# A change to a kernel

A Trainium2 kernel in raw Bass. Each change is traced through the code before it is run; then its result is given, and at the end why.

## The inputs

From the reference program:

~~~python
kernel_name = 'mk_recurrent_d1_jaxref_r4_8a5df0'
~~~

The reference program's inputs, by name, type and shape:

~~~text
L0_attn_hidden_states: float32 [8, 512, 512]
L0_attn_Wqkv_w: float32 [4096, 512]
L0_attn_Wqkv_b: float32 [4096]
L0_attn_lambda_q1: float32 [128]
L0_attn_lambda_k1: float32 [128]
L0_attn_lambda_q2: float32 [128]
L0_attn_lambda_k2: float32 [128]
L0_attn_subln_w: float32 [256]
L0_attn_out_w: float32 [512, 2048]
L0_attn_out_b: float32 [512]
L0_ffn_weight: float32 [512, 512]
L0_ffn_bias: float32 [512]
~~~

## The kernel

This version passes the check below. Parts that the changes do not touch are left out, as marked.

~~~python
import math
from collections import namedtuple
from contextlib import ExitStack
import concourse.bass as bass
from concourse import mybir
F32 = mybir.dt.float32
F16 = mybir.dt.float16
BF16 = mybir.dt.bfloat16
I32 = mybir.dt.int32
ALU = mybir.AluOpType
ACT = mybir.ActivationFunctionType
AX = mybir.AxisListType
MAX_REDUCE = bass.bass_isa.ReduceOp.max
P = 128
B, S, HID = 8, 512, 512
NT = S // P
NC = HID // P
G = 4
CH = 4096
D = 128
E = 2 * D
QC, KC, VC = 0, 16, 24
OC = 16
STEPS = 8
NS = G * STEPS
LAYER = 1
LAMBDA_INIT = 0.8 - 0.6 * math.exp(-0.3 * LAYER)
EPS = 1e-5
HID_ROOT = math.sqrt(HID) * 1.001
EXP_MASK = 0x7F800000
X_SCALE = 16.0
ON_SCALE = 2.0 ** 11
# ... lines 33 to 81 stand in the diff
    n = hi = v = ffn = 0
    rows = []
    for b in range(-1, B):
        steps = schedule(b > 0, b < B - 1) if b >= 0 else [PROLOGUE]
        for step in steps:
            row = []
            for kind, g, j in step:
                gate = 4 * b + j
# ... lines 90 to 97 left out
FIRST, PLAN, FILLS = plan()
assert len(FIRST) % 2 == 0
END = [Fill("out", 0, k, FILLS + k - (NT - 2), 0, 0, 0, 0, (B - 1) * NT + k) for k in (NT - 2, NT - 1)]
NSTEPS = B * NS
def place(n):
    return n // NS, n % NS // STEPS, n % STEPS, (n % STEPS // 2 + 1) * P
def fill_of(kind, b, g, j):
    rows = [FIRST, *PLAN]
    lo = max(0, b * NS + 1 - (NS // 4 if g == 0 and kind in ("q", "k", "v", "xT") else 0) - (2 if kind == "xT" else 0))
    for row in rows[lo:lo + NS + NS // 4]:
        for f in row:
            if (f.kind, f.g, f.j) == (kind, g, j):
                return f.n
    raise KeyError((kind, b, g, j))
# ... lines 112 to 124 left out
def build(nc, x_d, wqkv_d, bqkv_d, lq1_d, lk1_d, lq2_d, lk2_d, sub_d, ow_d, ob_d, fw_d, fb_d, out_d):
    x_v = x_d.rearrange("b (k p) h -> b p k h", p=P)
    out_v = out_d.rearrange("b (k p) h -> b p k h", p=P)
    ctx = ExitStack()
    with ctx:
        def sb(name, shape, dt):
            return ctx.enter_context(nc.sbuf_tensor(name, shape, dt))
        def sem(name):
            return ctx.enter_context(nc.semaphore(name))
# ... lines 134 to 136 left out
        xT = sb("xT", [P, 2, NC, S], F16)
# ... lines 138 to 140 left out
        qkv16 = qkv[:].bitcast(F16).rearrange("p (u n) -> p u n", u=2)
        qT = [qkv16[:, u, 0:4096].rearrange("p (s c t) -> p s c t", s=2, c=4) for u in range(2)]
        kT = [qkv16[:, u, 4096:6144].rearrange("p (s c t) -> p s c t", s=2, c=2) for u in range(2)]
        vv = [qkv16[:, u, 6144:8192].rearrange("p (s k e) -> p s k e", s=2, k=NT) for u in range(2)]
        xin = sb("xin", [P, NT, HID], F32)
        aq = sb("aq", [P, NT, HID], BF16)
# ... lines 147 to 160 stand in the diff
        vbias = sb("vbias", [P, G, E], F32)
        obias = sb("obias", [P, HID], F32)
        fbias = sb("fbias", [P, HID], F32)
# ... lines 164 to 170 stand in the diff
        scl = sb("scl", [P, G, 8], F32)
        bsc = sb("bsc", [P, G, 8], F32)
        ssc = sb("ssc", [P, 16], F32)
        small = sb("small", [P, 64], F32)
        neglam, sigma, cout = small[:, 0:1], small[:, 1:2], small[:, 2:3]
        eg = small[:, 4:8]
        subs = small[:, 8:10]
        minushalf = small[:, 10:11]
        eps = small[:, 11:12]
        apart = small[:, 40:41]
# ... lines 181 to 195 stand in the diff
        am = sb("am", [P, 3, 16], F32)
        ps = ctx.enter_context(nc.psum_tensor("ps", [P, 8, 512], F32))
        fbank = [ps[:, 0, :], ps[:, 1, :]]
        sc_ps = [ps[:, 2:4, :], ps[:, 4:6, :]]
        o_ps = [ps[:, 6, 0:E], ps[:, 7, 0:E]]
# ... lines 201 to 205 left out
        ld_fw = sem("ld_fw")
        ld_x = sem("ld_x")
        ld_res = sem("ld_res")
        res_free = sem("res_free")
        consts = sem("consts")
# ... lines 211 to 219 left out
        su_hi = sem("su_hi")
        su_free = sem("su_free")
# ... lines 222 to 234 stand in the diff
        var_done = sem("var_done")
        norm_done = sem("norm_done")
        on_hi = sem("on_hi")
        on_lo = sem("on_lo")
        oT_done = [sem(f"oT_done{h}") for h in range(2)]
        fill_done = sem("fill_done")
# ... lines 241 to 243 left out
        v_lo = sem("v_lo")
        tanh_done = sem("tanh_done")
        tanh_one = sem("tanh_one")
        gate_done = sem("gate_done")
        gated = sem("gated")
        summed = sem("summed")
        stat1 = sem("stat1")
        stat2 = sem("stat2")
# ... lines 252 to 254 left out
        xn_done = sem("xn_done")
        q_link = sem("q_link")
        step_done = sem("step_done")
        q_added = sem("q_added")
        round_done = sem("round_done")
        q_done = sem("q_done")
        block = ctx.enter_context(nc.Block())
        def wait(eng, s, value):
            if isinstance(value, int) and value <= 0:
                return
            eng.wait_ge(s, value)
        def slot(kind, n):
            t = n if kind == "w" else n + 4
            base = qkv if t < 8 else heads
# ... lines 269 to 281 left out
        def _(sp):
# ... lines 283 to 289 left out
            for n, v in enumerate((lq1_d, lk1_d, lq2_d, lk2_d)):
                sp.dma_start(lam4[:, n * D:(n + 1) * D], v.partition_broadcast(P)).then_inc(ld_lam, 16)
# ... lines 292 to 295 left out
            sp.dma_start(obias[:], ob_d.partition_broadcast(P)).then_inc(ld_bias, 16)
            sp.dma_start(fbias[:], fb_d.partition_broadcast(P)).then_inc(ld_bias, 16)
            for n in range(4, 16):
                load_w(n)
            sp.dma_start(gate[:], fw_d.rearrange("(k p) h -> p k h", p=P)).then_inc(ld_fw, 16)
            for n in range(8):
                sp.wait_ge(su_sq, n // 4 + 2)
                sp.wait_ge(su_pe, 2 * (n + 5))
                nb, half = n // 2, n % 2
                sp.dma_start(slot("o", n), ow_d[nb * P:(nb + 1) * P, half * 1024:(half + 1) * 1024]
                             .rearrange("p (a n) -> p a n", a=2)).then_inc(ld_ow[n], 16)
# ... lines 307 to 315 stand in the diff
                wait(sp, on_lo, n + 1)
                if b and g == 0:
                    sp.wait_ge(fill_done, fill_of("out", b, 0, i) + 1)
                c = 4 * g + 2 * h
                sp.dma_start_transpose(oT[:, c:c + 2, :, i * P:(i + 1) * P].rearrange("p c s t -> p (c s) t"),
                                       on[:, h].rearrange("p c s t -> p (c s t)")).then_inc(oT_done[h], 16)
            def residual(b, k):
                sp.dma_start(xres[:], x_v[b, :, k, :]).then_inc(ld_res, 16)
# ... lines 324 to 352 stand in the diff
                    residual(B - 1, k)
                store(B - 1, k)
            sp.wait_ge(res_free, 16 + 16 * B * NT)
        @block.tensor
        def _(pe):
            mm, tr = nc.tensor.matmul, nc.tensor.transpose
            def split3(out, pairs, start=True, stop=True):
                n = len(pairs)
                for j, ((ah, al), (bh, bl)) in enumerate(pairs):
                    mm(out, ah, bh, start=start and j == 0, stop=False)
                    mm(out, ah, bl, start=False, stop=False)
                    last = mm(out, al, bh, start=False, stop=stop and j == n - 1)
                return last
            def fill(f):
                kind, g, j = f.kind, f.g, f.j
                wait(pe, fill_free, f.n - 1)
# ... lines 369 to 385 left out
                elif kind in ("aT", "wT"):
                    src = aq[:, j, :] if kind == "aT" else gate[:, j, :].bitcast(BF16)
# ... lines 388 to 392 left out
                else:
# ... lines 394 to 396 left out
                    first, end = LAST_PIECES[j][g] if kind == "last" else (0, OC)
# ... lines 398 to 402 left out
                    if end == OC:
                        for h in range(2):
                            pe.wait_ge(oT_done[h], 16 * (heads_in + (G - 1) * NT))
                        last = split3(bank, pairs[OC - 4:], start=False)
                last.then_inc(fill_done, 1)
            def scores(n):
                b, g, r, w = place(n)
# ... lines 410 to 416 stand in the diff
                    out = sc_ps[n % 2][:, m, 0:w]
                    qh, ql = q[:, 0, 2 * h + m, tok], q[:, 1, 2 * h + m, tok]
                    mm(out, qh, k[:, 0, m, 0:w], start=True, stop=False)
                    mm(out, qh, k[:, 1, m, 0:w], start=False, stop=False)
                    last = mm(out, ql, k[:, 0, m, 0:w], start=False, stop=True)
# ... lines 422 to 436 stand in the diff
            for kind, n in setup_order():
                if kind == "fill":
                    if n < NT:
                        pe.wait_ge(xn_done, n + 1)
                    elif n == NT:
# ... lines 442 to 445 left out
                if kind == "scores":
                    pe.wait_ge(fill_free, len(PROLOGUE) - 4)
                    scores(0)
                    continue
# ... lines 450 to 456 stand in the diff
                wait(pe, su_free, m - (SETUP_BANKS - 1))
                for c in range(4):
                    last = tr(setup_bank(m)[:, c * P:(c + 1) * P], slot(kind, n // 2)[:, n % 2, c * P:(c + 1) * P], ident[:])
# ... lines 460 to 474 stand in the diff
                        pe.wait_ge(fill_free, fill_of("aT", b, 0, f.j) + 1)
                    fill(f)
                attend(n)
            for f in END:
                fill(f)
        @block.scalar
        def _(act):
            run = nc.scalar.activation
            act.wait_ge(su_req, 1)
            run(lamv[:, 2:4], lamv[:, 0:2], ACT.Exp).then_inc(su_exp, 1)
# ... lines 485 to 499 left out
            def o_square(t):
                act.wait_ge(ld_ow[t], 16)
                nb, c0 = t // 2, t % 2 * 8
                ins = run(wout[:, 0, c0:c0 + 8, nb * P:(nb + 1) * P],
                          slot("o", t).rearrange("p a (c n) -> p (a c) n", n=P), ACT.Square,
                          accum_out=oamax[:, t:t + 1])
# ... lines 506 to 516 left out
            def fill(f):
                kind, g, j, n = f.kind, f.g, f.j, f.n
                bank = fbank[n % 2]
                if kind in ("q", "k"):
                    act.wait_ge(fill_done, n + 1)
                    run(dst(kind, g, j, 0), bank, ACT.Identity, bias=bsc[:, g, scol(kind, g, j):scol(kind, g, j) + 1])\
                        .then_inc(fill_hi, 1)
                elif kind == "xT":
                    act.wait_ge(fill_done, n + 1)
                    run(xT[:, 0, :, j * P:(j + 1) * P], bank.rearrange("p (a n) -> p a n", a=NC),
                        ACT.Copy, scale=X_SCALE).then_inc(fill_hi, 1)
                elif kind == "v":
                    act.wait_ge(fill_free, n + 1)
                    run(vv[g % 2][:, 0, 2 * j:2 * j + 2, :], v32[:], ACT.Copy).then_inc(v_hi, 1)
                elif kind == "ffn":
                    act.wait_ge(fill_free, n + 1)
                    wait(act, gate_done, f.gate)
                    wait(act, v_lo, f.v)
# ... lines 535 to 553 stand in the diff
                    .then_inc(sq_done, 1)
            def normalised(n):
                h = n % 2
# ... lines 557 to 563 stand in the diff
                if kind == "fill":
                    fill(FIRST[n])
                elif kind == "w":
                    if n >= WB - 8:
                        o_square(n - (WB - 8))
                    elif n % 8 < 4:
                        for a in range(2):
                            square(n // 8 * 8 + 8 + 2 * (n % 8) + a)
                    w_high(n)
# ... lines 573 to 591 stand in the diff
            normalised(NSTEPS - 1)
        @block.vector
        def _(dve):
            ts, tt, stt = nc.vector.tensor_scalar, nc.vector.tensor_tensor, nc.vector.scalar_tensor_tensor
# ... lines 596 to 600 left out
            def power_scale(out, value, power, done=None):
                link(ts(value, value, 2.0 ** -30, None, ALU.max))
                link(ts(value.bitcast(I32), value.bitcast(I32), EXP_MASK, None, ALU.bitwise_and))
                last = ts(out.bitcast(I32), value.bitcast(I32), -1.0, float((254 + power) << 23), ALU.mult, ALU.add)
                if done is not None:
# ... lines 606 to 619 stand in the diff
                elif op == 2:
                    wait(dve, q_link, base + 2)
                    ts(bits[:, 1, :], bits[:, 0, :], EXP_MASK, None, ALU.bitwise_and).then_inc(q_link, 1)
                    wait(dve, q_link, base + 3)
# ... lines 624 to 638 stand in the diff
            for c0, c1, col in ((KC, 8, 0), (QC, 16, 2), (VC, 8, 6)):
                last = nc.vector.tensor_copy(bgrp[:, :, col:col + c1 // G],
                                             bT[:, c0:c0 + c1].rearrange("p (g c) -> p g c", g=G))
            link(last)
            link(stt(out=babs, in0=bgrp, scalar=-1.0, in1=bgrp, op0=ALU.mult, op1=ALU.max))
# ... lines 644 to 695 left out
            nc.vector.tensor_reduce(out=lamv[:, 0:2], in_=lam2[:, 0:2 * D].rearrange("p (m d) -> p m d", m=2),
                                    axis=AX.X, op=ALU.add).then_inc(su_req, 1)
            def lambdas():
                dve.wait_ge(su_exp, 1)
                link(tt(lamv[:, 4:5], lamv[:, 2:3], lamv[:, 3:4], ALU.subtract))
                link(ts(lamv[:, 5:6], lamv[:, 4:5], LAMBDA_INIT, None, ALU.add))
                link(ts(neglam, lamv[:, 5:6], -1.0, None, ALU.mult))
# ... lines 703 to 724 stand in the diff
                if kind in ("q", "k"):
                    dve.wait_ge(fill_hi, f.hi + 1)
                    c = scol(kind, g, j)
                    stt(out=dst(kind, g, j, 1), in0=bank, scalar=bsc[:, g, c:c + 1], in1=dst(kind, g, j, 0),
                        op0=ALU.add, op1=ALU.subtract).then_inc(fill_free, 1)
                elif kind == "xT":
                    dve.wait_ge(fill_hi, f.hi + 1)
                    tok = slice(j * P, (j + 1) * P)
                    stt(out=xT[:, 1, :, tok], in0=bank.rearrange("p (a n) -> p a n", a=NC), scalar=X_SCALE,
                        in1=xT[:, 0, :, tok], op0=ALU.mult, op1=ALU.subtract).then_inc(fill_free, 1)
                elif kind == "v":
                    dve.wait_ge(fill_done, n + 1)
                    wait(dve, v_lo, f.v)
                    wait(dve, gate_done, f.ffn)
                    tt(v32[:], bank.rearrange("p (a e) -> p a e", a=2),
                       vbias[:, g, :].unsqueeze(1).broadcast_to([P, 2, E]), ALU.add).then_inc(fill_free, 1)
                elif kind == "aT":
                    dve.wait_ge(fill_done, n + 1)
                    nc.vector.tensor_copy(aqT[:].rearrange("p a n -> p (a n)"), bank.bitcast(BF16)[:, 0:HID])\
                        .then_inc(fill_free, 1)
                elif kind == "wT":
                    dve.wait_ge(fill_done, n + 1)
                    nc.vector.tensor_copy(wffn[:, :, j * P:(j + 1) * P],
                                          bank.bitcast(BF16)[:, 0:HID].rearrange("p (a n) -> p a n", a=NC))\
                        .then_inc(fill_free, 1)
                elif kind == "ffn":
                    dve.wait_ge(fill_done, n + 1)
                    wait(dve, gated, f.gate - NT + 1)
                    tt(gate[:, j, :], bank, fbias[:], ALU.add).then_inc(fill_free, 1)
                elif kind == "last" and LAST_PIECES[j][g][1] < OC:
                    dve.wait_ge(fill_done, n + 1)
                    nc.vector.memset(apart, 0.0).then_inc(fill_free, 1)
                else:
                    dve.wait_ge(fill_done, n + 1)
                    dve.wait_ge(res_free, 16 * (f.out + 1))
                    stt(out=res[:], in0=bank, scalar=cout, in1=obias[:], op0=ALU.mult, op1=ALU.add)\
                        .then_inc(fill_free, 1)
            def maxima(n, m):
                b, g, r, w = place(n)
                u = n % 2
                dve.wait_ge(scores_done, n + 1)
                c = 4 * g + 2 * (r % 2) + m
                sc = sc_ps[u][:, m, 0:w]
                nc.vector.tensor_tensor_reduce(sc, sc, mask[:, S - w:S], ssc[:, c:c + 1], BIG, ALU.add, ALU.min,
# ... lines 769 to 797 stand in the diff
                ts(xin[:, k, :], xin[:, k, :], mv[:, 0:1], rstd[:, 1:2], ALU.subtract, ALU.mult).then_inc(xn_done, 1)
            dve.wait_ge(ld_bias, 48)
            dve.wait_ge(res_free, 16)
            for kind, n in setup_order():
                if kind == "fill":
                    fill(FIRST[n])
                    if n == len(PROLOGUE) - 2:
                        o_bound()
                elif kind == "scores":
# ... lines 807 to 853 stand in the diff
        @block.gpsimd
        def _(pool):
            pt = nc.gpsimd.tensor_tensor
            for m in (ident, identb, mask):
                nc.gpsimd.memset(m[:], 0.0).then_inc(consts, 1)
            pool.wait_ge(consts, 3)
            for m in (ident, identb):
                nc.gpsimd.affine_select(out=m[:], in_=m[:], compare_op=ALU.not_equal, fill=1.0, base=0,
# ... lines 862 to 876 stand in the diff
                wait(pool, veps, n + 1)
                pt(rstd[:, 1:2], rstd[:, 0:1], minushalf, ALU.pow).then_inc(rstd_done, 1)
            def normalise(k, n):
                pt(xin[:, k, :], xin[:, k, :], mv[:, 0:1].broadcast_to([P, HID]), ALU.subtract).then_inc(centred, 1)
                wait(pool, rstd_done, n + 1)
                wait(pool, centred, n - (NT - 1))
                pt(xin[:, k, :], xin[:, k, :], rstd[:, 1:2].broadcast_to([P, HID]), ALU.mult).then_inc(xn_done, 1)
# ... lines 884 to 888 left out
            def bounds(g):
# ... lines 890 to 893 left out
                link(pt(b, b, root_hid.broadcast_to([P, 8]), ALU.mult))
                link(pt(b, b, babs[:, g, :], ALU.add))
                nc.gpsimd.partition_all_reduce(amax[:, g, :], b, P, MAX_REDUCE).then_inc(su_red, 1)
            for k in range(NT):
                root(k)
# ... lines 899 to 906 stand in the diff
                   ALU.subtract).then_inc(v_lo, 1)
            v_low(0, 0, 0)
            pool.wait_ge(su_req, 2)
            link(pt(otmp[:, 0:1], otmp[:, 0:1], half, ALU.pow))
            nc.gpsimd.partition_all_reduce(otmp[:, 2:4], otmp[:, 0:2], P, MAX_REDUCE).then_inc(su_red, 1)
            v_low(0, 1, 1)
            def gating(f):
                pool.wait_ge(tanh_done, f.gate + 1)
                pt(t2, t2, one.broadcast_to([P, HID]), ALU.add).then_inc(tanh_one, 1)
                pool.wait_ge(tanh_one, f.gate + 1)
                pt(gate[:, f.j, :], t2, gate[:, f.j, :], ALU.mult).then_inc(gate_done, 1)
            def finish(f):
                pool.wait_ge(fill_free, f.n + 1)
                pt(res[:], res[:], gate[:, f.j, :], ALU.mult).then_inc(gated, 1)
                pool.wait_ge(gated, f.out + 1)
                pool.wait_ge(ld_res, (f.out + 1) * 16)
# ... lines 923 to 943 stand in the diff
                    norm_of(n - 1)
                    for f in PLAN[n - 1]:
                        if f.kind == "ffn":
# ... lines 947 to 966 stand in the diff
                    finish(f)
_INS = ["L0_attn_hidden_states", "L0_attn_Wqkv_w", "L0_attn_Wqkv_b", "L0_attn_lambda_q1", "L0_attn_lambda_k1",
# ... lines 969 to 985 left out
~~~

## The check

Each version is built for the chip and then run in the instruction-level simulator with its race detector on. The run must end, and the outputs must be finite and agree with the reference within bounds. A version can fail by a data race, a semaphore race, a deadlock, NaN or inf, wrong values, a read of memory that it has not written, or a refusal by the build. The simulator fills memory that was never written with NaN and refuses most reads of bytes that still belong to an earlier tile. The race detector takes semaphore waits and drains, with what follows from them, as order. Queue order serves between TensorE's matmuls and transposes, except in the row-tile case below; on another engine it does not order a compute instruction's write after an earlier compute instruction's read, whatever the distance. It also counts as data races, when nothing orders them, two engines on one PSUM bank and 32-partition quadrant, reads included; two matmuls from different row tiles of one tiling mode into one bank and quadrant; and two Pool instructions in which different Q7 cores both read or both write the same 16 partitions, the cores being counted from each operand's start partition. A wait on an engine's compute instruction covers its earlier compute instructions. Most reads of SBUF or PSUM bytes last written under another tensor's name are refused, padding included.

## Change 1, to the kernel above

~~~diff
--- before.py
+++ after.py
@@ -33,49 +33,48 @@
 SQ_SCALE = 2.0 ** -4 / ON_SCALE
 MASKED = -2.0 ** 126
 BIG = 2.0 ** 127
+AHEAD = 2
+PH = 4 - AHEAD
 ROUND = (22 << 23) + (1 << 22)
 QUANT = 6
 QLINKS = 5
-PREP = 2 + QUANT
-NORM_STEPS = [9, 12, 15, 18]
-QUANT_STEPS = [12, 17, 23, 27]
-PREP_AT = [(0, 0), (0, 1)] + [(0, 1), (1, 1), (2, 1), (2, 2), (3, 2), (4, 2)]
-ROUND_AT = 3
+QUANT_AT = {(s, slot): [(k + a, op) for a, op in ops] for s, k in ((1, 0), (3, 2)) for slot, ops in (
+    ("maxima", [(0, 0), (0, 1), (0, 2), (0, 3)]),
+    ("projected", [(0, 4), (0, 5), (1, 0), (1, 1), (1, 2), (1, 3)]),
+    ("end", [(1, 4), (1, 5)]))}
+NORM_AT = {(5, "projected"): 0, (5, "end"): 1, (7, "projected"): 2, (7, "end"): 3}
+X_STEP = 4
+W_STEP = STEPS
+PROJ_AT = range(STEPS)
 PROJ = [("k", 0), ("k", 1), ("q", 0), ("q", 1), ("q", 2), ("q", 3), ("v", 0), ("v", 1)]
 LAST_PIECES = [[(0, 1), (1, 2), (2, 3), (3, 4), (4, 6), (6, 9), (9, 12), (12, 16)], [(0, 16)]]
 LAST_STEP = 3 * STEPS - 2
 def schedule(has_prev, has_next):
     steps = [[] for _ in range(NS)]
     for g in (1, 2, 3):
-        at = range(STEPS) if g < 3 else (0, 0, 1, 1, 2, 3, 4, 5)
+        at = PROJ_AT if g < 3 else (0, 0, 1, 1, 2, 3, 4, 5)
         for s, (kind, j) in zip(at, PROJ):
             steps[(g - 1) * STEPS + s].append((kind, g, j))
     for k in range(NT):
         if has_prev:
             steps[2 * k + 1].append(("out", 0, k))
-        first = STEPS if has_next else LAST_STEP
+        first = LAST_STEP if not has_next else STEPS if has_prev else W_STEP + 6
         steps[first + 2 * k].append(("aT", 0, k))
         steps[first + 2 * k + 1].append(("ffn", 0, k))
     if not has_prev:
         for k in range(NT):
-            steps[2 * k + 2].insert(0, ("wT", 0, k))
+            steps[W_STEP + 2 + k].insert(0, ("wT", 0, k))
     if has_next:
         last = 3 * STEPS
         for k in range(NT):
             steps[last - 2 + k // 2].append(("xT", 0, k))
-        for s, (kind, j) in enumerate(PROJ):
+        for s, (kind, j) in zip(PROJ_AT, PROJ):
             steps[last + s].append((kind, 0, j))
     else:
         pieces = [(k, p) for k in range(NT - 2) for p in range(len(LAST_PIECES[k]))]
         for s, (k, p) in enumerate(pieces):
             steps[LAST_STEP + s].insert(0, ("last", p, k))
     return steps
-def prep_share(s, slot):
-    return [(k, op) for k in range(NT) for op in range(PREP)
-            if PREP_AT[op] == (s - (NORM_STEPS if op < 2 else QUANT_STEPS)[k], slot)]
-def weight_share(s, slot):
-    at = {(0, 0): (0, 1), (0, 1): (2,), (0, 2): (3,), (1, 2): (4, 5)}
-    return [(s // 2, op) for op in at.get((s % 2, slot), ())] if s < 2 * NT else []
 PROLOGUE = [("xT", 0, k) for k in range(NT)] + [(kind, 0, j) for kind, j in PROJ]
 Fill = namedtuple("Fill", "kind g j n hi v ffn gate out")
 def plan():
@@ -147,14 +146,13 @@
         aqT = sb("aqT", [P, NC, P], BF16)
         gate = sb("gate", [P, NT, HID], F32)
         pp = sb("pp", [P, S], F32)
-        ph = sb("ph", [P, 2, 2 * S], F16)
-        pT = sb("pT", [P, 2, 2 * NT, P], F16)
+        ph = sb("ph", [P, PH, 2 * S], F16)
+        pT = sb("pT", [P, AHEAD, 2 * NT, P], F16)
         on = sb("on", [P, 2, 2, 2, P], F16)
         junk = sb("junk", [P, E], BF16)
         v32 = sb("v32", [P, 2, E], F32)
         res = sb("res", [P, HID], F32)
         xres = sb("xres", [P, HID], F32)
-        q1, q2 = res, xres
         ident = sb("ident", [P, P], F32)
         identb = sb("identb", [P, P], BF16)
         mask = sb("mask", [P, S], BF16)
@@ -164,7 +162,7 @@
         bnat = v32[0:34, 0, 0:P]
         lam4, lam2 = pp, v32[:, 1, :]
         t2 = v32[:].rearrange("p a e -> p (a e)")
-        spare = ph[:, 1, :].bitcast(F32)
+        spare = pT[:, 1, :, :].rearrange("p c t -> p (c t)").bitcast(F32)
         bT = spare[:, 0:34]
         babs, bgrp, bound = [spare[:, 64 + 32 * t:96 + 32 * t].rearrange("p (g c) -> p g c", g=G) for t in range(3)]
         amax = sb("amax", [P, G, 8], F32)
@@ -181,15 +179,17 @@
         half = small[:, 41:42]
         root_hid = small[:, 42:43]
         one = small[:, 43:44]
+        minusone = small[:, 44:45]
         oamax = small[:, 12:20]
         lamv = small[:, 24:32]
         otmp = small[:, 32:40]
         ebias = sb("ebias", [P, 2, 2], F32)
-        psum_l = sb("psum_l", [P, 4, 2], F32)
+        psum_l = sb("psum_l", [P, 6, 2], F32)
         recip = sb("recip", [P, 1], F32)
+        var = sb("var", [P, 1], F32)
         coef = sb("coef", [P, 2], F32)
         sumsq = sb("sumsq", [P, 2], F32)
-        norm = sb("norm", [P, 4, 4], F32)
+        norm = sb("norm", [P, 6, 2], F32)
         stats = sb("stats", [P, 6], F32)
         mv = sb("mv", [P, 2], F32)
         rstd = sb("rstd", [P, 2], F32)
@@ -222,13 +222,12 @@
         scores_done = sem("scores_done")
         max_done = sem("max_done")
         exp_done = sem("exp_done")
-        l2_done = sem("l2_done")
         recip_done = sem("recip_done")
         coef_done = sem("coef_done")
         comb_done = sem("comb_done")
         ph_hi = sem("ph_hi")
         ph_lo = sem("ph_lo")
-        pT_done = [sem(f"pT_done{u}") for u in range(2)]
+        pT_done = [sem(f"pT_done{u}") for u in range(AHEAD)]
         pv_done = sem("pv_done")
         sq_done = sem("sq_done")
         eps_done = sem("eps_done")
@@ -307,9 +306,9 @@
             def transpose_p(n):
                 w = place(n)[3]
                 wait(sp, ph_lo, n + 1)
-                wait(sp, pv_done, n - 1)
-                sp.dma_start_transpose(pT[:, n % 2, 0:2 * w // P, :], ph[:, n % 2, 0:2 * w])\
-                  .then_inc(pT_done[n % 2], 16)
+                wait(sp, pv_done, n - AHEAD + 1)
+                sp.dma_start_transpose(pT[:, n % AHEAD, 0:2 * w // P, :], ph[:, n % PH, 0:2 * w])\
+                  .then_inc(pT_done[n % AHEAD], 16)
             def transpose_o(n):
                 b, g, r, _ = place(n)
                 i, h = r // 2, r % 2
@@ -324,29 +323,30 @@
             def store(b, k):
                 sp.wait_ge(summed, b * NT + k + 1)
                 sp.dma_start(out_v[b, :, k, :], res[:]).then_inc(res_free, 16)
-            transpose_p(0)
+            for n in range(AHEAD - 1):
+                transpose_p(n)
             for n in range(NSTEPS):
                 b, s = n // NS, n % NS
-                if s == 0:
-                    sp.wait_ge(fill_done, fill_of("xT", b, 0, NT - 1) + 1)
+                if n + AHEAD - 1 < NSTEPS:
+                    transpose_p(n + AHEAD - 1)
+                if n == NSTEPS - 1:
+                    store(b, 0)
+                    residual(b, 1)
+                if n:
+                    transpose_o(n - 1)
+                if s == X_STEP and b + 1 < B:
                     sp.wait_ge(q_done, b * NT + 2 * NT if b else NT)
-                    if b + 1 < B:
-                        sp.dma_start(xin[:], x_v[b + 1]).then_inc(ld_x, 16)
-                    if b:
-                        residual(b - 1, 0)
+                    sp.dma_start(xin[:], x_v[b + 1]).then_inc(ld_x, 16)
+                if s == 0 and b:
+                    if b == 1:
+                        sp.wait_ge(q_done, 2 * NT)
+                    residual(b - 1, 0)
                 if b and s in (3, 5, 7, 9):
                     store(b - 1, (s - 3) // 2)
                     if s < 9:
                         residual(b - 1, (s - 1) // 2)
                 if b == B - 1 and s == LAST_STEP:
                     residual(b, 0)
-                if b == B - 1 and s == NS - 1:
-                    store(b, 0)
-                    residual(b, 1)
-                if n + 1 < NSTEPS:
-                    transpose_p(n + 1)
-                if n:
-                    transpose_o(n - 1)
             transpose_o(NSTEPS - 1)
             for k in range(1, NT):
                 if k > 1:
@@ -410,7 +410,7 @@
                 i, h = r // 2, r % 2
                 if r < 2 and n >= 2:
                     pe.wait_ge(fill_free, fill_of("q", b, g, 2 * h + 1) + 1)
-                wait(pe, comb_done, n - 1)
+                wait(pe, ph_lo, n - 1)
                 for m in range(2):
                     q, k = qT[g % 2], kT[g % 2]
                     tok = slice(i * P, w)
@@ -422,15 +422,15 @@
                 last.then_inc(scores_done, 1)
             def attend(n):
                 b, g, r, w = place(n)
-                i, u = r // 2, n % 2
+                i, u, t = r // 2, n % 2, n % AHEAD
                 if r in (0, 4):
                     pe.wait_ge(v_lo, 8 * b + 2 * g + (1 if r == 0 else 2))
-                pe.wait_ge(pT_done[u], 16 * (n // 2 + 1))
+                pe.wait_ge(pT_done[t], 16 * (n // AHEAD + 1))
                 wait(pe, on_lo, n - 1)
                 v = vv[g % 2]
-                split3(o_ps[u], [((pT[:, u, k, :], pT[:, u, i + 1 + k, :]), (v[:, 0, k, :], v[:, 1, k, :]))
+                split3(o_ps[u], [((pT[:, t, k, :], pT[:, t, i + 1 + k, :]), (v[:, 0, k, :], v[:, 1, k, :]))
                                  for k in range(i + 1)]).then_inc(pv_done, 1)
-            pe.wait_ge(consts, 11)
+            pe.wait_ge(consts, 12)
             pe.wait_ge(ld_small, 32)
             tr(ps[:, 7, 0:34], bnat, ident[0:34, 0:34]).then_inc(su_bT, 1)
             pe.wait_ge(su_link, 1)
@@ -450,7 +450,8 @@
                 if kind == "ahead":
                     pe.wait_ge(su_free, WB + OB)
                     pe.wait_ge(fill_free, len(PROLOGUE) - 2)
-                    scores(1)
+                    for a in range(1, AHEAD):
+                        scores(a)
                     continue
                 m = n + (WB if kind == "o" else 0)
                 pe.wait_ge((ld_w if kind == "w" else ld_ow)[n // 2], 16)
@@ -460,15 +461,15 @@
                 last.then_inc(su_pe, 1)
             for n in range(NSTEPS):
                 b, s = n // NS, n % NS
-                if n + 2 < NSTEPS:
-                    scores(n + 2)
+                if n + AHEAD < NSTEPS:
+                    scores(n + AHEAD)
                 for f in PLAN[n]:
                     if f.kind == "xT":
                         pe.wait_ge(xn_done, (b + 1) * NT + f.j + 1)
                     elif f.kind == "k" and f.g == 0 and f.j == 0:
                         pe.wait_ge(fill_free, fill_of("xT", b + 1, 0, NT - 1) + 1)
                     elif f.kind == "aT":
-                        pe.wait_ge(q_done, b * NT + (NT if b else 0) + f.j + 1 + (0 if b else NT))
+                        pe.wait_ge(q_done, b * NT + (NT if b else 0) + f.j + 1)
                     elif f.kind == "wT":
                         pe.wait_ge(q_done, NT + f.j + 1)
                     elif f.kind == "ffn":
@@ -535,19 +536,20 @@
                     run(t2, gate[:, j, :], ACT.Tanh, scale=0.5).then_inc(tanh_done, 1)
             def exps(n):
                 u, w = n % 2, place(n)[3]
-                wait(act, l2_done, n - 3)
+                wait(act, eps_done, n - 5)
                 for a, m in enumerate((1, 0)):
                     act.wait_ge(max_done, 2 * n + a + 1)
                     sc = sc_ps[u][:, m, 0:w]
                     if m == 0:
-                        wait(act, ph_lo, n)
+                        wait(act, comb_done, n)
                     run(sc if m else pp[:, 0:w], sc, ACT.Exp, bias=ebias[:, u, m:m + 1], scale=-1.0,
-                        accum_out=psum_l[:, n % 4, m:m + 1]).then_inc(exp_done, 1)
+                        accum_out=psum_l[:, n % 6, m:m + 1]).then_inc(exp_done, 1)
             def p_hi(n):
                 u, w = n % 2, place(n)[3]
                 act.wait_ge(comb_done, n + 1)
-                wait(act, pT_done[u], 16 * (n // 2))
-                run(ph[:, u, 0:w], pp[:, 0:w], ACT.Copy, scale=sigma).then_inc(ph_hi, 1)
+                if n >= PH:
+                    act.wait_ge(pT_done[(n - PH) % AHEAD], 16 * ((n - PH) // AHEAD + 1))
+                run(ph[:, n % PH, 0:w], sc_ps[u][:, 1, 0:w], ACT.Copy, scale=sigma).then_inc(ph_hi, 1)
             def square_o(n):
                 act.wait_ge(pv_done, n + 1)
                 run(junk[:], o_ps[n % 2], ACT.Square, scale=SQ_SCALE, accum_out=sumsq[:, n % 2:n % 2 + 1])\
@@ -557,7 +559,7 @@
                 act.wait_ge(norm_done, n + 1)
                 wait(act, oT_done[h], 16 * (n // 2))
                 run(on[:, h, :, 0, :], o_ps[h].rearrange("p (c t) -> p c t", c=2), ACT.Copy,
-                    scale=norm[:, n % 4, 2:3]).then_inc(on_hi, 1)
+                    scale=norm[:, n % 6, 1:2]).then_inc(on_hi, 1)
             for n in range(8):
                 square(n)
             for kind, n in setup_order():
@@ -573,19 +575,20 @@
                 elif kind == "scores":
                     exps(0)
                 elif kind == "ahead":
-                    p_hi(0)
-                    exps(1)
+                    for a in range(1, AHEAD):
+                        p_hi(a - 1)
+                        exps(a)
                 else:
                     o_high(n)
             for n in range(NSTEPS):
                 if n:
                     square_o(n - 1)
-                if n + 1 < NSTEPS:
-                    p_hi(n + 1)
+                if n + AHEAD - 1 < NSTEPS:
+                    p_hi(n + AHEAD - 1)
                 if n:
                     normalised(n - 1)
-                if n + 2 < NSTEPS:
-                    exps(n + 2)
+                if n + AHEAD < NSTEPS:
+                    exps(n + AHEAD)
                 for f in PLAN[n]:
                     fill(f)
             square_o(NSTEPS - 1)
@@ -606,14 +609,15 @@
                     last.then_inc(done, 1)
                     last = nc.vector.memset(apart, 0.0)
                 link(last)
-            def quantise(op, src, out, n, base):
+            def quantise(op, src, q1, q2, out, n):
                 def blk(v):
                     return v.rearrange("p (a n) -> p a n", n=32)
                 def wide(v):
                     return v.unsqueeze(2).broadcast_to([P, 16, 32])
-                bits = am[:].bitcast(I32)
+                bits, base = am[:].bitcast(I32), n * QLINKS
                 if op == 0:
-                    ts(q1[:].bitcast(I32), src.bitcast(I32), EXP_MASK, None, ALU.bitwise_and).then_inc(q_link, 1)
+                    wait(dve, round_done, n)
+                    ts(q1.bitcast(I32), src.bitcast(I32), EXP_MASK, None, ALU.bitwise_and).then_inc(q_link, 1)
                 elif op == 1:
                     nc.vector.tensor_reduce(out=am[:, 0, :], in_=blk(src), axis=AX.X, op=ALU.max,
                                             apply_absolute_value=True).then_inc(q_link, 1)
@@ -624,15 +628,15 @@
                     ts(bits[:, 2, :], bits[:, 1, :], float(ROUND - (2 << 23)), None, ALU.add).then_inc(q_link, 1)
                 elif op == 3:
                     wait(dve, q_link, base + 4)
-                    stt(out=blk(q1[:].bitcast(I32)), in0=blk(q1[:].bitcast(I32)), scalar=float(ROUND),
+                    stt(out=blk(q1.bitcast(I32)), in0=blk(q1.bitcast(I32)), scalar=float(ROUND),
                         in1=wide(bits[:, 2, :]), op0=ALU.add, op1=ALU.max).then_inc(step_done, 1)
                 elif op == 4:
                     wait(dve, round_done, n + 1)
-                    stt(out=blk(q2[:]), in0=wide(am[:, 1, :]), scalar=1.5, in1=blk(q2[:]), op0=ALU.mult,
+                    stt(out=blk(q2), in0=wide(am[:, 1, :]), scalar=1.5, in1=blk(q2), op0=ALU.mult,
                         op1=ALU.min).then_inc(q_link, 1)
                 else:
                     wait(dve, q_link, base + 5)
-                    stt(out=blk(out), in0=wide(am[:, 1, :]), scalar=-1.5, in1=blk(q2[:]), op0=ALU.mult,
+                    stt(out=blk(out), in0=wide(am[:, 1, :]), scalar=-1.5, in1=blk(q2), op0=ALU.mult,
                         op1=ALU.max).then_inc(q_done, 1)
             dve.wait_ge(su_bT, 1)
             link(nc.vector.tensor_copy(bT, ps[:, 7, 0:34]))
@@ -703,22 +707,23 @@
                 link(tt(lamv[:, 6:7], lamv[:, 5:6], neglam, ALU.max))
                 link(ts(lamv[:, 7:8], lamv[:, 6:7], float(S), 1.0, ALU.mult, ALU.add))
                 power_scale(sigma, lamv[:, 7:8], 14)
-            def prepare(k, op, n, loaded, quant, base):
-                if op == 0:
-                    wait(dve, xn_done, n)
-                    if k == 0:
-                        wait(dve, ld_x, loaded)
-                    nc.vector.bn_stats(stats[:], xin[:, k, :]).then_inc(stat1, 1)
-                elif op == 1:
-                    wait(dve, stat1, n + 1)
-                    nc.vector.memset(apart, 0.0)
-                    nc.vector.bn_aggr(mv[:], stats[:]).then_inc(stat2, 1)
-                else:
-                    if op == 2:
-                        wait(dve, xn_done, n + 1)
-                        if k == 0:
-                            wait(dve, res_free, 16 * (n - NT + 1))
-                    quantise(op - 2, xin[:, k, :], aq[:, k, :], quant, base)
+            def layer_norm(k, n, loaded):
+                wait(dve, xn_done, n)
+                if k == 0:
+                    wait(dve, ld_x, loaded)
+                nc.vector.bn_stats(stats[:], xin[:, k, :]).then_inc(stat1, 1)
+                wait(dve, stat1, n + 1)
+                nc.vector.memset(apart, 0.0)
+                nc.vector.bn_aggr(mv[:], stats[:]).then_inc(stat2, 1)
+            def quantise_x(b, k, op):
+                if (k, op) == (0, 0):
+                    wait(dve, v_lo, STEPS * b + 2)
+                    wait(dve, gate_done, b * NT)
+                quantise(op, xin[:, k, :], t2 if b else res[:], xin[:, k, :], aq[:, k, :], b * NT + k + (NT if b else 0))
+            def quantise_w(k, op):
+                if (k, op) == (0, 0):
+                    dve.wait_ge(ld_fw, 16)
+                quantise(op, gate[:, k, :], res[:], xres[:], gate[:, k, :].bitcast(BF16)[:, 0:HID], NT + k)
             def fill(f):
                 kind, g, j, n = f.kind, f.g, f.j, f.n
                 bank = fbank[n % 2]
@@ -769,29 +774,22 @@
                                                ebias[:, u, m:m + 1]).then_inc(max_done, 1)
             def combine(n):
                 u, w = n % 2, place(n)[3]
-                l1, l2 = psum_l[:, n % 4, 0:1], psum_l[:, n % 4, 1:2]
-                dve.wait_ge(exp_done, 2 * n + 2)
-                nc.vector.reciprocal(recip[:], l2).then_inc(recip_done, 1)
-                dve.wait_ge(recip_done, n + 1)
-                stt(out=coef[:, u:u + 1], in0=recip[:], scalar=neglam, in1=l1, op0=ALU.mult, op1=ALU.mult)\
-                    .then_inc(coef_done, 1)
                 dve.wait_ge(coef_done, n + 1)
-                stt(out=pp[:, 0:w], in0=sc_ps[u][:, 1, 0:w], scalar=coef[:, u:u + 1], in1=pp[:, 0:w],
+                stt(out=sc_ps[u][:, 1, 0:w], in0=sc_ps[u][:, 1, 0:w], scalar=coef[:, u:u + 1], in1=pp[:, 0:w],
                     op0=ALU.mult, op1=ALU.add).then_inc(comb_done, 1)
             def p_lo(n):
                 u, w = n % 2, place(n)[3]
                 dve.wait_ge(ph_hi, n + 1)
-                stt(out=ph[:, u, w:2 * w], in0=pp[:, 0:w], scalar=sigma, in1=ph[:, u, 0:w],
+                stt(out=ph[:, n % PH, w:2 * w], in0=sc_ps[u][:, 1, 0:w], scalar=sigma, in1=ph[:, n % PH, 0:w],
                     op0=ALU.mult, op1=ALU.subtract).then_inc(ph_lo, 1)
             def normalised_lo(n):
                 h = n % 2
                 dve.wait_ge(on_hi, n + 1)
                 stt(out=on[:, h, :, 1, :], in0=o_ps[h].rearrange("p (c t) -> p c t", c=2),
-                    scalar=norm[:, n % 4, 2:3], in1=on[:, h, :, 0, :], op0=ALU.mult, op1=ALU.subtract)\
+                    scalar=norm[:, n % 6, 1:2], in1=on[:, h, :, 0, :], op0=ALU.mult, op1=ALU.subtract)\
                     .then_inc(on_lo, 1)
             for k in range(NT):
-                for op in range(2):
-                    prepare(k, op, k, 16, k, 0)
+                layer_norm(k, k, 16)
                 if k == 0:
                     lambdas()
                 dve.wait_ge(rstd_done, k + 1)
@@ -807,47 +805,48 @@
                     maxima(0, 1)
                     maxima(0, 0)
                 elif kind == "ahead":
-                    combine(0)
-                    maxima(1, 1)
-                    p_lo(0)
-                    maxima(1, 0)
+                    for a in range(1, AHEAD):
+                        combine(a - 1)
+                        maxima(a, 1)
+                        p_lo(a - 1)
+                        maxima(a, 0)
                 elif kind == "w":
                     if n % 8 == 0:
                         scales(n // 8)
                     w_low(n)
-                    k, at = divmod(n - 8, 6)
-                    if at in (0, 4) and 0 <= k < NT:
-                        for op in range(2, PREP - 2) if at == 0 else range(PREP - 2, PREP):
-                            prepare(k, op, k, 16, k, k * QLINKS)
                 else:
                     if n == 0:
                         o_scales()
                     o_low(n)
-            def prepare_some(b, s, slot):
-                for k, op in weight_share(s, slot) if b == 0 else ():
-                    if (k, op) == (0, 0):
-                        dve.wait_ge(ld_fw, 16)
-                    quantise(op, gate[:, k, :], gate[:, k, :].bitcast(BF16)[:, 0:HID], NT + k, (NT + k) * QLINKS)
-                for k, op in prep_share(s, slot) if b + 1 < B else ():
-                    prepare(k, op, b * NT + NT + k, (b + 2) * 16, b * NT + 2 * NT + k,
-                            QLINKS * (b * NT + 2 * NT + k))
+            def prepare(b, s, slot):
+                for k, op in QUANT_AT.get((s, slot), ()):
+                    quantise_x(b, k, op)
+                if b == 0 and W_STEP <= s < W_STEP + NT and slot != "projected":
+                    for op in range(4) if slot == "maxima" else range(4, QUANT):
+                        quantise_w(s - W_STEP, op)
+                if (s, slot) in NORM_AT and b + 1 < B:
+                    layer_norm(NORM_AT[s, slot], (b + 1) * NT + NORM_AT[s, slot], (b + 2) * 16)
             for n in range(NSTEPS):
                 b, s = n // NS, n % NS
-                if n + 1 < NSTEPS:
-                    combine(n + 1)
-                if n + 2 < NSTEPS:
-                    maxima(n + 2, 1)
-                if n + 1 < NSTEPS:
-                    p_lo(n + 1)
-                if n + 2 < NSTEPS:
-                    maxima(n + 2, 0)
-                prepare_some(b, s, 0)
+                if n + AHEAD - 1 < NSTEPS:
+                    combine(n + AHEAD - 1)
+                if n + AHEAD < NSTEPS:
+                    maxima(n + AHEAD, 1)
+                if n + AHEAD - 1 < NSTEPS:
+                    p_lo(n + AHEAD - 1)
+                if n + AHEAD < NSTEPS:
+                    maxima(n + AHEAD, 0)
+                prepare(b, s, "maxima")
                 if n:
                     normalised_lo(n - 1)
-                prepare_some(b, s, 1)
                 for f in PLAN[n]:
-                    fill(f)
-                prepare_some(b, s, 2)
+                    if f.kind != "out":
+                        fill(f)
+                prepare(b, s, "projected")
+                for f in PLAN[n]:
+                    if f.kind == "out":
+                        fill(f)
+                prepare(b, s, "end")
             normalised_lo(NSTEPS - 1)
             for f in END:
                 fill(f)
@@ -862,15 +861,15 @@
                                         pattern=[[-1, P]], channel_multiplier=1).then_inc(consts, 1)
             nc.gpsimd.affine_select(out=mask[:, S - P:S], in_=mask[:, S - P:S], compare_op=ALU.is_ge, fill=MASKED,
                                     base=0, pattern=[[-1, P]], channel_multiplier=1).then_inc(consts, 1)
-            for v, value in ((eps, EPS), (minushalf, -0.5), (half, 0.5), (root_hid, HID_ROOT), (one, 1.0)):
+            for v, value in ((eps, EPS), (minushalf, -0.5), (half, 0.5), (root_hid, HID_ROOT), (one, 1.0), (minusone, -1.0)):
                 nc.gpsimd.memset(v, value).then_inc(consts, 1)
             nc.gpsimd.memset(res[:], 0.0).then_inc(res_free, 16)
-            pool.wait_ge(consts, 11)
-            def round_off(src, n):
+            pool.wait_ge(consts, 12)
+            def round_off(src, q1, q2, n):
                 wait(pool, step_done, n + 1)
-                pt(q2[:], src, q1[:], ALU.add).then_inc(q_added, 1)
+                pt(q2, src, q1, ALU.add).then_inc(q_added, 1)
                 wait(pool, q_added, n + 1)
-                pt(q2[:], q2[:], q1[:], ALU.subtract).then_inc(round_done, 1)
+                pt(q2, q2, q1, ALU.subtract).then_inc(round_done, 1)
             def root(n):
                 wait(pool, stat2, n + 1)
                 pt(rstd[:, 0:1], mv[:, 1:2], eps, ALU.add).then_inc(veps, 1)
@@ -899,8 +898,11 @@
             bounds(0)
             for g in range(1, G):
                 bounds(g)
-                round_off(xin[:, g - 1, :], g - 1)
-            round_off(xin[:, NT - 1, :], NT - 1)
+            def round_x(b, k):
+                round_off(xin[:, k, :], t2 if b else res[:], xin[:, k, :], b * NT + k + (NT if b else 0))
+            def layer_norm(b, k):
+                root(b * NT + k)
+                normalise(k, b * NT + k)
             def v_low(g, j, nv):
                 pool.wait_ge(v_hi, nv + 1)
                 pt(vv[g % 2][:, 1, 2 * j:2 * j + 2, :], v32[:], vv[g % 2][:, 0, 2 * j:2 * j + 2, :],
@@ -923,21 +925,23 @@
                 pt(res[:], res[:], xres[:], ALU.add).then_inc(summed, 1)
             def eps_of(n):
                 g = place(n)[1]
-                l1, nr = psum_l[:, n % 4, 0:1], norm[:, n % 4, :]
+                l1, l2, nr = psum_l[:, n % 6, 0:1], psum_l[:, n % 6, 1:2], norm[:, n % 6, :]
                 pool.wait_ge(exp_done, 2 * n + 2)
-                wait(pool, on_lo, n - 3)
-                pt(nr[:, 0:1], l1, l1, ALU.mult).then_inc(l2_done, 1)
-                pool.wait_ge(l2_done, n + 1)
-                pt(nr[:, 3:4], nr[:, 0:1], eg[:, g:g + 1], ALU.mult).then_inc(eps_done, 1)
+                pt(recip[:], l2, minusone, ALU.pow).then_inc(recip_done, 1)
+                pool.wait_ge(recip_done, n + 1)
+                nc.gpsimd.tensor_scalar(coef[:, n % 2:n % 2 + 1], recip[:], l1, neglam, ALU.mult, ALU.mult)\
+                  .then_inc(coef_done, 1)
+                wait(pool, on_lo, n - 5)
+                nc.gpsimd.tensor_scalar(nr[:, 0:1], l1, l1, eg[:, g:g + 1], ALU.mult, ALU.mult).then_inc(eps_done, 1)
             def norm_of(n):
-                nr = norm[:, n % 4, :]
+                nr = norm[:, n % 6, :]
                 pool.wait_ge(sq_done, n + 1)
                 pool.wait_ge(eps_done, n + 1)
-                pt(nr[:, 1:2], nr[:, 3:4], sumsq[:, n % 2:n % 2 + 1], ALU.add).then_inc(var_done, 1)
+                pt(var[:], nr[:, 0:1], sumsq[:, n % 2:n % 2 + 1], ALU.add).then_inc(var_done, 1)
                 pool.wait_ge(var_done, n + 1)
-                pt(nr[:, 2:3], nr[:, 1:2], minushalf, ALU.pow).then_inc(norm_done, 1)
-            eps_of(0)
-            eps_of(1)
+                pt(nr[:, 1:2], var[:], minushalf, ALU.pow).then_inc(norm_done, 1)
+            for n in range(AHEAD):
+                eps_of(n)
             for n in range(NSTEPS):
                 b, s = n // NS, n % NS
                 if n:
@@ -947,20 +951,21 @@
                             gating(f)
                         elif f.kind == "out" or f.kind == "last" and LAST_PIECES[f.j][f.g][1] == OC:
                             finish(f)
-                if b == 0 and s % 2 == 1 and s < 2 * NT:
-                    round_off(gate[:, s // 2, :], NT + s // 2)
-                for k in range(NT) if b + 1 < B else ():
-                    if s == NORM_STEPS[k]:
-                        root(b * NT + NT + k)
-                    if s == NORM_STEPS[k] + 1:
-                        normalise(k, b * NT + NT + k)
-                    if s == QUANT_STEPS[k] + ROUND_AT:
-                        round_off(xin[:, k, :], b * NT + 2 * NT + k)
+                if s in (6, 8) and b + 1 < B:
+                    layer_norm(b + 1, s // 2 - 2 if s == 6 else 3)
+                if s in (1, 3):
+                    round_x(b, s - 1)
+                if b == 0 and W_STEP <= s < W_STEP + NT:
+                    round_off(gate[:, s - W_STEP, :], res[:], xres[:], NT + s - W_STEP)
                 for f in PLAN[n]:
                     if f.kind == "v":
                         v_low(f.g, f.j, f.v)
-                if n + 2 < NSTEPS:
-                    eps_of(n + 2)
+                if n + AHEAD < NSTEPS:
+                    eps_of(n + AHEAD)
+                if s in (1, 3):
+                    round_x(b, s)
+                if s in (5, 7) and b + 1 < B:
+                    layer_norm(b + 1, s - 5)
             norm_of(NSTEPS - 1)
             for f in [*PLAN[NSTEPS - 1], *END]:
                 if f.kind == "out" or f.kind == "last" and LAST_PIECES[f.j][f.g][1] == OC:
~~~

### Trace

1. Hunks in order.
 - Constants: AHEAD=2, PH=2; the quantise and norm tables become QUANT_AT and NORM_AT; X_STEP=4, W_STEP=8. `schedule` moves wT to steps 10..13 and batch 0's aT/ffn to 14..21.
 - Buffers: ph stays [P,2,1024] and pT [P,2,8,128]. The names q1, q2 go; `spare` moves from ph[:,1] to pT[:,1]. psum_l and norm become 6 deep; `var` and `minusone` are new.
 - Semaphores: l2_done goes.
 - SP: transposes, store and xin load reordered.
 - PE: scores waits ph_lo; the aT wait changes.
 - ACT: exps waits eps_done n-5 and comb_done n; p_hi reads PSUM.
 - DVE: combine writes PSUM, the reciprocal leaves it, quantise takes scratch arguments, and out fills come after "projected".
 - Pool: reciprocal by pow, coef, eps, round_off and layer_norm placement, and one more constant.

2. Constants. The count is 3 memsets, 2 identity selects, one mask select, 5 values = 11; with minusone, 12. Both waits say 12. Column 44 of small is used by no other printed name (43 is one, 40 apart). It closes.

3. `spare` in pT[:,1]: 8·128 fp16 = 2048 B = 512 fp32; babs, bgrp, bound end at column 160. ph[:,1] had the same size. transpose_p(1) is the first overwrite and writes pT[:,1,0:2]. It waits ph_lo 2; p_lo(1) follows the whole setup on DVE, and Pool's `bounds` reads feed su_red, which DVE's scales need. pT is one tensor name, and PE reads only transposed chunks 0:2w/P. It closes.

4. PSUM score bank pair u. combine(n) writes sc_ps[u][:,1], p_hi(n) (ACT) reads it after comb_done n+1, p_lo(n) (DVE) after ph_hi n+1. scores(n+2) waits ph_lo(n+1), so all reads of pair u are past. For scores(2) the wait is ph_lo ≥ 1. The m=0 bank was read by exps(n), covered through comb_done. Is exps' read of bank m=0 alongside combine on bank m=1 a clash? combine needs coef_done, which needs exp_done 2n+2. The banks are fp32 and 2 KiB each, so the output is 4-byte; only one PSUM tensor enters the stt. It closes.

5. pp: exps(n), m=0, writes pp after comb_done ≥ n, so combine(n-1) has read it. p_hi and p_lo no longer read pp. In setup exps(1) waits comb_done ≥ 1, issued in "ahead". It closes.

6. ph: p_hi(n) writes ph[:,n%2] after pT_done[(n-2)%2] ≥ 16((n-2)//2+1) = 16(n//2), the former value, for n ≥ 2. That transpose also had read the low half, so p_lo is covered through ph_hi. transpose_p(n) waits pv_done n-1, so attend(n-2) has finished with pT[n%2]. pv_done precedes the first write of slot 1 by nothing, as step 3 showed that harmless.

7. Pool coef. recip[:] is a single buffer: eps_of(n+1) writes it while eps_of(n)'s tensor_scalar read on the same engine may be unordered. Who closes it? eps_of(n+1) waits exp_done 2n+4; exps(n+1) m=0 waits comb_done n+1, and combine(n) waited coef_done n+1, the read. So exp_done 2n+4 implies coef is done. coef[n%2] rewritten by n+2 follows comb_done n+2. It closes. DVE maxima write ebias for n+2 after scores(n+2), itself after ph_lo(n+1), so after exps(n+1).

8. psum_l slot n%6: exps(n) waits eps_done n-5, so eps_of(n-6) has finished and its recip reads are earlier. norm slot: nr[:,0:1] waits on_lo n-5, i.e. normalised_lo(n-6), after norm_of(n-6); ACT's read precedes on_hi. `var` is written by norm_of(n): its reader, the pow of n-1, gave norm_done n. sq_done n+1: square_o(n) comes after normalised(n-2) on ACT only, and attend(n) waits on_lo n-1. Is norm_done n implied? square_o(n) is issued after normalised(n-1) in ACT's program, whose act.wait_ge(norm_done, n) blocks the queue. So sq_done n+1 follows norm_done ≥ n. It closes.

9. Quantise in batch 0. s=1 maxima: k=0 op0 waits round_done ≥ 0, v_lo ≥ 2, and writes q1=res by DVE. Res was memset by Pool (res_free 16 awaited). Ops 0..3 of k=0, then 4,5 after round. Pool at n=1: round_x(0,0) comes after norm_of(0) and before v_low and eps_of(3). DVE op4 waits round_done 1 in "projected", after fills. Pool needs step_done 1, given at "maxima" with no wait on later work. k=1 ops 0..3 follow, then Pool's round_x(0,1) after eps_of(3). eps_of(3) needs exp_done 8: ACT's exps(3) at n=1 needs maxima(3), which DVE issues before prepare at n=1, and comb_done 3, given by combine(2) at n=1. No cycle. v_low with PLAN[1] needs only v_hi.

10. Round_off in place: q2=xin. `pt(q2, src, q1)` writes its own input elementwise, then subtracts q1. Op4 reads q2, op5 writes aq. Op1 read src earlier; Pool's write waits step_done. Op 3 sits behind q_link base+4, which covers op1's read. Base is n·5: ops 0,1,2a,2b,4 give five increments, and indices run batch 0: 0..3, weights 4..7, batch 1: 8..11, so b·4+4+k. Op0 of the next k waits round_done n; its q1 reads by Pool are finished. am row 0 rewritten by op1: the reader op2a precedes q_link base+3, awaited. am row 1 read by op5(n-1) against op2b of n, writing row 1 as `bits[:,1]`: same engine, needs order. Op2b waits q_link base+2; increments of n-1's op5 go to q_done, but a wait on an engine's later compute instruction covers its earlier compute instructions, and op0/op1 of n are later than op5. It closes.

11. Batch b ≥ 1: q1=t2, which is v32. At s=1 maxima it waits v_lo 8b+2 and gate_done 4b. Do v fills write v32 during s=1..3? With PROJ_AT the v of g=1 fall at s=6,7; g=0's v of the next batch at 30,31. v_lo 8b+2 includes those of this batch's g=0. ffn tanh writes t2 in steps 9..15, or 15,17,19,21 in batch 0, while v at s=14,15 use it too: v waits gate_done f.ffn, ffn waits v_lo f.v. At s=6, v waits v_lo f.v, not the quantise; but its DVE write follows op 4 waits of round_done on all four k at s=1 and s=3, so Pool's reads are done. It closes.

12. Res and weights. Batch 0 x uses res at steps 1,3; weights use res and xres at 8..11. Residual(0,0) loads xres at n=32 after q_done 8. For b ≥ 1, out fills write res at steps 1,3,5,7 while x uses t2, so no clash. Quantise_w op0 for k=0 waits round_done 4. Op4 on xres, then Pool's write of xres at k+1 comes after step_done, later than op5(k) on DVE: q_link waits cover it. Output is gate bytes 0:1024; op1 and Pool read gate before op5. wT(k) at step 10+k waits q_done 4+k+1: DVE does weight k at 8+k "end". Fine. The ffn fill at 15 writes gate[:,0,:] after aT/wT; fill wT for j=3 at step 13 is earlier in the PE queue and fill_done covers it.

13. aT in batch 0 waits q_done f.j+1, quantised at steps 1,3; for b ≥ 1 it waits 4b+4+j+1, right. aq is rewritten by batch b+1's op5 at its s=1: the aT reads of batch b happened at b's steps 8..14. Is this ordered for DVE? DVE's own aT fills waited fill_done. Closed, batch 0 at 14..20 likewise.

14. Xin load at s=4 waits q_done 4b+8 (b ≥ 1) or 4. DVE gives the last at s=3 "end", before transposes of s=4 matter. Xin readers also include the xT transposes, last at steps 22,23 of the previous batch; these set fill_done, and DVE's xT fill preceded quantise. q_done therefore implies it. DVE norm at s=5 "projected" waits ld_x 16(b+2): setup 16, batch 0 gives 32. Pool's layer_norm(b+1,0) at s=5 follows; k=1 at s=6 ((6//2)-2=1), k=2 at s=7, k=3 at s=8, in order. DVE k=1 waits xn_done of k=0, issued by Pool at the end of s=5; Pool's eps_of(n+2) there needs maxima already issued. No cycle. xn_done sequence 4(b+1)+k matches xT's wait.

15. The SP queue at s=4: the wait sits after transpose_p(5) and transpose_o(3), and Q work at s=3 "end" needs DVE fills only; in b ≥ 1 the out fill at s=3 comes before "end" and waits res_free for store(b-1,0), which SP issues at s=3, before that. Out at s=1 waits res_free 16(f.out+1), met by the previous store, or for b=1 by Pool's memset of res. Finish(f) for s=1 is Pool at n+1=2, needing residual at s=0. Store at s=3 waits summed. DVE out at s=3 waits it, while combine(5) at n=4 is later. SP at n=3 first ran transpose_p(4), needing p_lo(4) at DVE n=3, before the out fill. Closed.

16. Last batch: store(7,0) now at n=255 follows transpose_p and precedes transpose_o(254). The last pieces end at s=29 (k=0) and s=30 is k=1's single 16-piece, whose DVE fill waits res_free for store(7,0). That fill is at DVE n=254, in "out"? Its kind is "last", so it is filled before later work. At DVE n=254 nothing after is needed by SP before store(7,0), except transpose_p(255), whose p_lo is at n=254 before fills. SP at n=254 does transpose_o(253), needing on_lo from DVE n=254 before the fills. The move of the store past transpose_o(254) thus avoids a cycle: normalised_lo(254) comes at DVE n=255.

17. Pool legality: tensor_scalar with SBUF [P,1] scalars and mult is ordinary, pow with -1 parallels minushalf; no PSUM operand reaches Pool. The same 16-partition rule concerns different cores, and all operands start at partition 0. Xin in-place rounding leaves xin free to be overwritten, since normalised values are not used later: residual uses x_v.

18. Forecast: every traced handover closes. The riskiest new access is recip[:], single on Pool, closed by `wait(act, comb_done, n)` feeding exp_done. Remaining doubt lies in unprinted setup waits and Pool's pow accuracy, on which the Trainium skill does not say. A pass is expected.

Verdict before the run: it passes the check (chance of passing: 77 in 100).

### Result

The version passed the check.

## Why change 1 passed

A near version deadlocked:

~~~text
DeadlockException: Deadlock detected!
simulate(): machine quiescent with 9 timeline(s) still parked — deadlock:
  Core 0: DVE waits for SP, SP waits for DVE.
  Core 0: DVE is stuck at I-21577 (TensorScalarPtr, kernel.py:765): res_free (Sem130) is 464 and must be >= 480. SP I-1536 (DMACopy, kernel.py:325) would add 16, but comes 1 instruction after I-1534, where SP is stuck; 3 more instructions would add to it.
  Core 0: SP is stuck at I-1534 (DmaTransposeAnt, kernel.py:319): on_lo (Sem159) is 254 and must be >= 255. DVE I-21579 (TensorScalarPtr, kernel.py:788) would add 1, but comes 1 instruction after I-21577, where DVE is stuck; 1 more instruction would add to it.
[cut]
~~~

From that version to this one:

~~~diff
--- before.py
+++ after.py
@@ -330,4 +330,7 @@
                 if n + AHEAD - 1 < NSTEPS:
                     transpose_p(n + AHEAD - 1)
+                if n == NSTEPS - 1:
+                    store(b, 0)
+                    residual(b, 1)
                 if n:
                     transpose_o(n - 1)
@@ -345,7 +348,4 @@
                 if b == B - 1 and s == LAST_STEP:
                     residual(b, 0)
-                if b == B - 1 and s == NS - 1:
-                    store(b, 0)
-                    residual(b, 1)
             transpose_o(NSTEPS - 1)
             for k in range(1, NT):
~~~

The change could most easily have broken at the end of the last batch, between SP and DVE. With LAST_STEP = 22, the eight `last` pieces of k=0 fill s = 22..29 and the single piece of k=1 falls at s=30, so n=254. Its DVE fill (out index 29) waits `res_free` ≥ 16·30 = 480. The memset and the 28 earlier stores give 16 + 16·28 = 464; only `store(7, 0)` adds the missing 16. That fill comes in DVE's program before `normalised_lo(254)`, which DVE issues at n=255.

In this version SP at n=255 issues `store(b, 0)` under `if n == NSTEPS - 1:` before `transpose_o(n - 1)`, so the store needs nothing from behind the fill. It waits `summed` 29, which Pool gives at its n=254.

The near version kept the store after `transpose_o(254)`. That transpose waits `on_lo` ≥ 255, and the message shows the ring: DVE stuck on `res_free` 464 of 480, SP stuck on `on_lo` 254 of 255, each owing the other's increment. The deciding rule comes from the code and the message: a queue blocked at a wait issues nothing behind it.

On a chip. No chip run of this version is shown, and a pass in the simulator leaves that open.

The trace in hindsight. The forecast was right. Step 16 decided it: it found the fill at n=254, the store before `transpose_o(254)` and the avoided cycle.

Step 7 is false in "itself after ph_lo(n+1), so after exps(n+1)": the value n+1 marks `p_lo(n)` and proves only `exps(n)`, which is enough for that ebias slot.

Step 10 is false in "op2b of n, writing row 1" and "Op2b waits q_link base+2": the first instruction of op 2 writes row 1 after base+2; the second writes row 2 after base+3. The closure stands.

Step 11 leaves out the last batch, whose ffn fills fall at s = 23, 25, 27 and 29; the same `gate_done` and `v_lo` waits cover them.

Step 15 is false in "needs DVE fills only": op 4 at s=3 "end" also waits `round_done`, which Pool gives in its second `round_x` of that step. Pool does not wait for SP's `xin` load there, so no ring forms.

Step 18 names `recip` as the riskiest access, though the near run shows the store's place mattered. Step 3 leans on left-out setup lines. The pass settles the doubts on setup waits and Pool's pow accuracy for the simulator only.

To carry over. When stores and transposes are reordered on one DMA queue, take the last steps by hand: for each wait ahead of a store, check that the engine owing its increment is not itself held earlier by a wait for that store.
